# A change to a kernel

A Trainium2 kernel in raw Bass. Each change is traced through the code before it is run; then its result is given, and at the end why.

## The inputs

From the reference program:

~~~python
kernel_name = 'mk_adaln_d1_jaxref_r4_7e2388'
~~~

The reference program's inputs, by name, type and shape:

~~~text
L0_attn_query: float32 [4, 2048, 256]
L0_attn_Wq: float32 [256, 256]
L0_attn_Wk: float32 [256, 256]
L0_attn_Wv: float32 [256, 256]
L0_attn_Wo: float32 [256, 256]
L0_attn_lambda_q1: float32 [8]
L0_attn_lambda_k1: float32 [8]
L0_attn_lambda_q2: float32 [8]
L0_attn_lambda_k2: float32 [8]
L0_attn_subln_w: float32 [16]
L0_ffn_weight: float32 [256, 256]
L0_c: float32 [4, 256]
L0_wmod: float32 [256, 1536]
~~~

## The kernel

This version passes the check below. Parts that the changes do not touch are left out, as marked.

~~~python
from contextlib import ExitStack
import numpy as np
import concourse.bass as bass
from concourse import mybir
ALU = mybir.AluOpType
ACT = mybir.ActivationFunctionType
AX = mybir.AxisListType
F32 = mybir.dt.float32
BF16 = mybir.dt.bfloat16
P = 128
def wait_alone(eng, sem, value, passed):
    eng.wait_ge(sem, value)
    eng.sem_inc(passed, 1)
class Chain:
    def __init__(self, eng, sem, start, passed=None):
        self.eng, self.sem, self.start, self.count, self.passed = eng, sem, start, 0, passed
    def then(self, instruction):
        self.count += 1
        instruction.then_inc(self.sem, 1)
        self.eng.wait_ge(self.sem, self.start + self.count)
        if self.passed:
            self.eng.sem_inc(self.passed, 1)
def adaln_diff_attention(nc, x, wqT, wkT, wvT, woT, lq1, lk1, lq2, lk2, subln, wfT, cT, wmod, out):
    B, T, E = x.shape
    HD = lq1.shape[0]
    VD = 2 * HD
    NH = E // VD
    NS = 2 * NH
    NG = NS // 4
    CH = 512
    NC = T // CH
    NB = T // P
    BPC = CH // P
    EC = E // P
    PAIRS = 2
    SLOTS = 3
    PRING = 4
    LAG = 2
    VW = 32
    PARTS = 3
    UNITS = NC * NB
    BODY = 2 * UNITS
    SEGS = 2 * NC
    GP = NG // 2
# ... lines 45 to 48 left out
    BOX = NC + 1
    HEADROOM = 20.0
    MAX_SLACK = 80.0
    MAX_SIZE = 256.0
    LAMBDA_INIT = float(0.8 - 0.6 * np.exp(-0.3 * 12))
    SCALING = float(np.float32(HD ** -0.5))
# ... lines 55 to 63 stand in the diff
    v_scr = nc.dram_tensor("v_scr", [B, NG, P, NB, 2 * VW], F32, kind="Internal").ap()
    m_scr = nc.dram_tensor("m_scr", [B, PARTS, NS, T], BF16, kind="Internal").ap()
    attn_scr = nc.dram_tensor("attn_scr", [B, E, T], F32, kind="Internal").ap()
    mod_scr = nc.dram_tensor("mod_scr", [B, 6, E], F32, kind="Internal").ap()
    with ExitStack() as ctx:
        def sb(name, shape, dt=F32):
            return ctx.enter_context(nc.sbuf_tensor(name, shape, dt))
        def sem(name):
            return ctx.enter_context(nc.semaphore(name))
        ident = sb("ident", [P, P])
        ones = sb("ones", [P, P])
        neg_half = sb("neg_half", [P, 16])
        wq, wk, wv, wo, wf = (sb(f"w_{n}", [P, EC, E]) for n in ("q", "k", "v", "o", "f"))
# ... lines 77 to 86 left out
        w_low = sb("w_low", [P, EC, E])
# ... lines 88 to 94 left out
        queries = [sb(f"queries{i}", [P, PAIRS, T], BF16) for i in range(2)]
        values = [sb(f"values{i}", [P, NB, 2, VW]) for i in range(2)]
        probs = sb("probs", [P, PRING, PAIRS, 2, CH])
# ... lines 98 to 104 left out
        seg_ss = sb("seg_ss", [64, CH // 32])
# ... lines 106 to 111 left out
        a_cols = sb("a_cols", [P, 2, EC])
# ... lines 113 to 116 left out
        normed = sb("normed", [P, BPC, E])
        a_hT = sb("a_hT", [P, EC, CH])
        a_qk = sb("a_qk", [P, 4, CH])
        a_rest = sb("a_rest", [P, CH])
# ... lines 121 to 123 left out
        q_sign = sb("q_sign", [P, EC, 2, T], BF16)
        a_parts = sb("a_parts", [P, 4, PARTS, CH], BF16)
        a_v = sb("a_v", [P, NG, BPC, 2, VW])
        e_attn = sb("e_attn", [P, EC, CH])
        e_x = sb("e_x", [P, BPC, E])
        e_cols = sb("e_cols", [P, 2, EC])
        e_gate = sb("e_gate", [P, 2, E])
# ... lines 131 to 135 left out
        e_hT = sb("e_hT", [P, EC, CH])
        e_y = sb("e_y", [P, BPC, E])
        head_mask = sb("head_mask", [P, NS // EC])
        box_w = sb("box_w", [P, EC, 2, NS // EC, BOX], BF16)
        m_mean = sb("m_mean", [P, EC])
        m_size = sb("m_size", [P, 4, EC])
        m_slack = sb("m_slack", [P, NB * NS])
        m_crit = sb("m_crit", [P, 3])
# ... lines 144 to 150 stand in the diff
        pv = ps[:, 6, :]
        aux = ps[:, 7, :]
        sp_passed, pool_passed, pe_passed, dve_passed = (sem(f"{e}_passed") for e in ("sp", "pool", "pe", "dve"))
# ... lines 154 to 168 left out
        a_loaded = sem("a_loaded")
        a_var = sem("a_var")
        a_rstd_done = sem("a_rstd_done")
        a_normed = sem("a_normed")
        a_product = sem("a_product")
        a_evacuated = sem("a_evacuated")
        a_bounded = sem("a_bounded")
        a_split = sem("a_split")
# ... lines 177 to 183 stand in the diff
        e_var = sem("e_var")
        e_rstd_done = sem("e_rstd_done")
        e_normed = sem("e_normed")
        e_chain = sem("e_chain")
        e_stored = sem("e_stored")
        m_open = sem("m_open")
# ... lines 190 to 202 stand in the diff
        exp_done = sem("exp_done")
        pv_done = sem("pv_done")
        pv_read = sem("pv_read")
# ... lines 206 to 213 left out
        def _(sp):
# ... lines 215 to 218 left out
            for i, v in enumerate((lq1, lk1, lq2, lk2)):
                sp.dma_start(lam_in[:, i, :], v.rearrange("(o d) -> o d", o=1).broadcast_to([P, HD])).then_inc(small_loaded, DMA)
            sp.dma_start(subln_sb[:, :], subln.rearrange("(o d) -> o d", o=1).broadcast_to([64, VD])).then_inc(small_loaded, DMA)
            sp.wait_ge(mod_done, 1)
            sp.dma_start(mod_scr, mod_sb[:, :, :]).then_inc(mod_stored, DMA)
# ... lines 224 to 235 stand in the diff
                             a_parts[:, i, :, :]).then_inc(a_stored, DMA)
            def a_store_v(job, b, tc):
                sp.wait_ge(a_evacuated, (job + 1) * A_STEPS)
# ... lines 239 to 258 stand in the diff
                        at = 64 * half + HD * r
                        for tile, scr, part in ((queries[buf], q_scr, qp), (keys[buf], k_scr, kp)):
                            src = scr[bass.ds(b, 1), part, bass.ds(g * 4 * HD + half * 2 * HD, 2 * HD), :]
                            sp.dma_start(tile[at:at + HD, :, :], src.rearrange("o (s d) t -> d (o s) t", d=HD)).then_inc(loaded, DMA)
            def group_rows(b, g, buf):
                rows_of(b, g, buf, group_loaded[buf])
# ... lines 265 to 283 stand in the diff
                wait_alone(sp, m_flag_set, b + 1, sp_passed)
# ... lines 285 to 301 stand in the diff
                    after, before = (b + 1) % B, (b + B - 1) % B
# ... lines 303 to 308 stand in the diff
                            with sp.If(b < B - 1):
                                a_store_qk(body + NC, after, gp, 2 * (s - 1))
                                a_store_qk(body + NC, after, gp, 2 * (s - 1) + 1)
# ... lines 312 to 327 stand in the diff
                        if s == NC:
                            with sp.If(gp < GP - 1):
                                sp.wait_ge(pv_done, body * BODY + UNITS)
# ... lines 331 to 342 stand in the diff
            nc.gpsimd.memset(neg_half[:, :], -0.5).then_inc(consts_set, 1)
            nc.gpsimd.memset(ident[:, :], 0.0).then_inc(ident_set, 1)
# ... lines 345 to 359 left out
            nc.gpsimd.memset(a_v[:, :, :, :, VD:VD + 1], 1.0).then_inc(consts_set, 1)
            def a_power(job):
                pool.wait_ge(a_var, job + 1)
# ... lines 363 to 382 stand in the diff
                    ejob = (body + (B - 1) * GP) % (B * GP)
                    with pool.If(b < B - 1):
# ... lines 385 to 398 left out
        def _(act):
            act.wait_ge(small_loaded, 6 * DMA)
# ... lines 401 to 406 stand in the diff
                    act.wait_ge(scores_ready, body * (2 * BODY) + n + 1)
                    if n % PAIRS == 0 and u >= PRING:
                        act.wait_ge(pv_done, body * BODY + u - PRING + 1)
                    nc.scalar.activation(probs[:, u % PRING, n % PAIRS, :, :], slots[n % SLOTS], ACT.Exp).then_inc(exp_done, 1)
        @block.tensor
        def _(pe):
# ... lines 413 to 418 left out
            pe.wait_ge(w_sum_done, 1)
            pe.wait_ge(consts_set, 8)
# ... lines 421 to 465 stand in the diff
                    pe.wait_ge(exp_done, body * (2 * BODY) + n - SLOTS + 1)
                for half in range(2):
# ... lines 468 to 471 left out
            def weighted(body, u):
# ... lines 473 to 476 left out
                for pair in range(PAIRS):
                    for half in range(2):
                        j = 32 * (2 * pair + half)
                        last = nc.tensor.matmul(pv[j:j + VW, :], values[buf][:, blk, half, :], probs[:, u % PRING, pair, half, :],
                                                start=(blk == 0), stop=(blk == NB - 1))
# ... lines 482 to 507 stand in the diff
                            pe.wait_ge(m_reduced, (runs * NG + g) * (4 * NB) + n + 1)
                            for k in range(NC):
                                last = nc.tensor.matmul(ps[:, 4 * (n % 2) + k, :], queries[0][at:at + KQ, pair, blk * P:(blk + 1) * P],
# ... lines 511 to 521 stand in the diff
                    for u in range(BODY + LAG):
                        if u < BODY:
                            if u % UNITS == 0:
                                buf = u // UNITS
                                pe.wait_ge(group_loaded[buf], (body + 1) * (GROUP_LOADS * DMA))
                            for n in (PAIRS * u, PAIRS * u + 1):
# ... lines 528 to 535 stand in the diff
                            elif i < A_STEPS + E_STEPS:
                                with pe.If(b > 0):
# ... lines 538 to 544 stand in the diff
            link = Chain(dve, start_chain, 0)
# ... lines 546 to 573 left out
            link.then(V.tensor_tensor(wf[:, :, :], wf[:, :, :], w_low[:, :, :], ALU.subtract))
# ... lines 575 to 580 stand in the diff
                for n in range(BPC):
                    last = V.bn_stats(stats[:, n, :], src[:, n, :])
                link.then(last)
                dve.sem_inc(dve_passed, 1)
# ... lines 585 to 587 left out
                V.tensor_scalar(ve[:, :], moments[:, :, 1], EPS, None, ALU.add).then_inc(var_sem, 1)
                dve.wait_ge(rstd_sem, job + 1)
                for n in range(BPC):
# ... lines 591 to 597 stand in the diff
                wait_alone(dve, a_evacuated, job * A_STEPS + 3 + i, dve_passed)
                src, at = a_qk[:, i, :], bass.ds(tc, 1)
# ... lines 600 to 603 left out
                else:
                    V.tensor_reduce(box[:, c, 0, at], src, axis=AX.X, op=ALU.max)
                    V.tensor_reduce(box[:, c, 1, at], src, axis=AX.X, op=ALU.min)
# ... lines 607 to 634 stand in the diff
                V.tensor_tensor(dst[:, n0:n0 + 2, :], e_tmp[:, :, :], base[:, n0:n0 + 2, :], ALU.add).then_inc(e_evacuated, 1)
                wait_alone(dve, e_evacuated, job * E_STEPS + i + 1, dve_passed)
                if i == 1:
                    norm(link, e_x2, e_ve, e_rstd, e_var, e_rstd_done, job, e_normed)
            def segment(body, s):
# ... lines 640 to 660 left out
                for h in range(2):
                    q = slice(32 * h, 32 * h + 32)
                    last = V.scalar_tensor_tensor(seg_a[:, :, h * VD:(h + 1) * VD], seg_n[q, :, :], 1.0 - LAMBDA_INIT,
                                                  subln_sb[q, :].rearrange("p (o d) -> p o d", o=1).broadcast_to([32, NQ, VD]), ALU.mult, ALU.mult)
# ... lines 665 to 679 stand in the diff
                link.then(last)
# ... lines 681 to 684 left out
                last.then_inc(m_open, 1)
                for sign in range(2):
                    V.tensor_reduce(m_size[:, sign, :], box[:, :, sign, 0:NC], axis=AX.X, op=ALU.max, apply_absolute_value=True)
                link.then(V.tensor_reduce(m_size[:, 2, :], a_qabs[:, :, :], axis=AX.X, op=ALU.max))
# ... lines 689 to 704 stand in the diff
                    runs = dve.snap(exact_runs, min_val=0, max_val=B - 1)
                    with dve.Fori(0, NG) as g:
                        for n in range(4 * NB):
                            head, blk = n // NB, n % NB
# ... lines 709 to 738 stand in the diff
    from concourse.bass_utils import run_bass_kernel_spmd as _run
# ... lines 740 to 759 left out
~~~

## The check

Each version is built for the chip and then run in the instruction-level simulator with its race detector on. The run must end, and the outputs must be finite and agree with the reference within bounds. A version can fail by a data race, a semaphore race, a deadlock, NaN or inf, wrong values, a read of memory that it has not written, or a refusal by the build. The simulator fills memory that was never written with NaN and refuses most reads of bytes that still belong to an earlier tile.

## Change 1, to the kernel above

~~~diff
--- before.py
+++ after.py
@@ -55,9 +55,15 @@
     EPS = 1e-5
     A_STEPS, E_STEPS = 8, 6
     STEP_UNITS = [NB * (n // 2) + (9, 13)[n % 2] for n in range(A_STEPS + E_STEPS)]
-    S_LINKS, E_LINKS, M_LINKS = 7, 6, 14
+    M_STEPS = 8 + 1 + NC
+    M_GROUPS = {3: [0, 1, 2], 4: [3, 4, 5], 5: [6, 7, 8], 6: [9, 10, 11]}
+    M_UNITS = {NB * s + 10 + k: i for s, steps in M_GROUPS.items() for k, i in enumerate(steps)} | {NB * 6 + 14: 12}
+    S_LINKS, E_LINKS, P_LINKS = 7, 6, 4
+    M_LINKS = 2 + 4 + 8 + 1 + P_LINKS * NC
     GROUP_LOADS = 2 * 2 * len(QK_ROWS) + 2 + 1
     ROW_LOADS = 2 * 2 * len(QK_ROWS)
+    EXACT_LOADS = (NG + 1) * ROW_LOADS + 1 + 2
+    A_STORES = 4 + NG
     DMA = 16
     q_scr = nc.dram_tensor("q_scr", [B, PARTS, E, T], BF16, kind="Internal").ap()
     k_scr = nc.dram_tensor("k_scr", [B, PARTS, E, T], BF16, kind="Internal").ap()
@@ -144,7 +150,7 @@
         m_worst = sb("m_worst", [1, 1])
         m_flag = sb("m_flag", [1, 1], mybir.dt.int32)
         m_cols = sb("m_cols", [P, NB, NS])
-        m_rows = probs[0:NS, 0, :, :, :].rearrange("p a b t -> p (a b t)")
+        m_rows = w_low[0:NS, :, :].rearrange("p c f -> p (c f)")
         m_parts = wmod_sb[0:NS, :, :].rearrange("p c f -> p (c f)").bitcast(BF16).rearrange("p (i t) -> p i t", i=PARTS)
         ps = ctx.enter_context(nc.psum_tensor("ps", [P, 8, 512], F32))
         slots = [ps[:, 2 * s:2 * s + 2, :] for s in range(SLOTS)]
@@ -177,7 +183,12 @@
         a_pool_chain = sem("a_pool_chain")
         a_chain = sem("a_chain")
         a_stored = sem("a_stored")
+        a_cols_loaded = sem("a_cols_loaded")
+        a_head = sem("a_head")
+        a_rest_done = sem("a_rest_done")
+        a_middle = sem("a_middle")
         e_loaded = sem("e_loaded")
+        e_mod_loaded = sem("e_mod_loaded")
         e_open = sem("e_open")
         e_product = sem("e_product")
         e_evacuated = sem("e_evacuated")
@@ -190,13 +201,16 @@
         m_rows_loaded = sem("m_rows_loaded")
         m_scores = sem("m_scores")
         m_reduced = sem("m_reduced")
-        m_transposed = sem("m_transposed")
-        m_bounds = sem("m_bounds")
+        m_product = sem("m_product")
+        m_evacuated = sem("m_evacuated")
         m_crit_done = sem("m_crit_done")
-        m_crit_row = sem("m_crit_row")
         m_flag_set = sem("m_flag_set")
         m_chain = sem("m_chain")
         m_done = sem("m_done")
+        exact_product = sem("exact_product")
+        exact_evacuated = sem("exact_evacuated")
+        exact_chain = sem("exact_chain")
+        exact_done = sem("exact_done")
         m_stored = sem("m_stored")
         group_loaded = [sem(f"group_loaded{i}") for i in range(2)]
         scores_ready = sem("scores_ready")
@@ -224,12 +238,13 @@
             sp.wait_ge(mod_stored, DMA)
             def inside(value, most, why):
                 return nc.s_assert_within(value, 0, most, skip_runtime_bounds_check_because=why)
-            def a_loads(b, tc):
+            def a_load(b, tc):
                 sp.dma_start(a_x[:, :, :], x[bass.ds(b, 1), bass.ds(tc * CH, CH), :].rearrange("o (n p) e -> p (o n) e", p=P)).then_inc(a_loaded, DMA)
+            def a_columns(b):
                 for c in range(EC):
-                    sp.dma_start(a_cols[:, :, c], mod_scr[bass.ds(b, 1), 0:2, c * P:(c + 1) * P].rearrange("o k p -> p (o k)"), allow_slow_non_contiguous=True).then_inc(a_loaded, DMA)
+                    sp.dma_start(a_cols[:, :, c], mod_scr[bass.ds(b, 1), 0:2, c * P:(c + 1) * P].rearrange("o k p -> p (o k)"), allow_slow_non_contiguous=True).then_inc(a_cols_loaded, DMA)
             def a_store_qk(job, b, tc, i):
-                wait_alone(sp, a_split, job * 4 + i + 1, sp_passed)
+                wait_alone(sp, a_split, (job + 1) * 4 + i + 1, sp_passed)
                 dst = (q_scr, k_scr)[i // 2]
                 c = i % 2
                 sp.dma_start(dst[bass.ds(b, 1), :, c * P:(c + 1) * P, bass.ds(tc * CH, CH)].rearrange("o s p t -> p (o s) t"),
@@ -239,20 +254,20 @@
                 for g in range(NG):
                     sp.dma_start(v_scr[bass.ds(b, 1), g, :, bass.ds(tc * BPC, BPC), :].rearrange("o p n w -> p (o n) w"),
                                  a_v[:, g, :, :, :].rearrange("p n h w -> p n (h w)")).then_inc(a_stored, DMA)
-            def a_wait(job):
-                wait_alone(sp, a_stored, (job + 1) * (4 + NG) * DMA, sp_passed)
+            def a_wait(jobs):
+                wait_alone(sp, a_stored, (jobs + 1) * A_STORES * DMA, sp_passed)
             def e_loads(b, tc):
                 for c in range(EC):
                     sp.dma_start(e_attn[:, c, :], attn_scr[bass.ds(b, 1), c * P:(c + 1) * P, bass.ds(tc * CH, CH)].rearrange("o p t -> p (o t)")).then_inc(e_loaded, DMA)
                 sp.dma_start(e_x[:, :, :], x[bass.ds(b, 1), bass.ds(tc * CH, CH), :].rearrange("o (n p) e -> p (o n) e", p=P)).then_inc(e_loaded, DMA)
+            def e_modulation(b):
                 for c in range(EC):
-                    sp.dma_start(e_cols[:, :, c], mod_scr[bass.ds(b, 1), 3:5, c * P:(c + 1) * P].rearrange("o k p -> p (o k)"), allow_slow_non_contiguous=True).then_inc(e_loaded, DMA)
+                    sp.dma_start(e_cols[:, :, c], mod_scr[bass.ds(b, 1), 3:5, c * P:(c + 1) * P].rearrange("o k p -> p (o k)"), allow_slow_non_contiguous=True).then_inc(e_mod_loaded, DMA)
                 for i, kind in enumerate((2, 5)):
-                    sp.dma_start(e_gate[:, i, :], mod_scr[bass.ds(b, 1), kind, :].broadcast_to([P, E])).then_inc(e_loaded, DMA)
+                    sp.dma_start(e_gate[:, i, :], mod_scr[bass.ds(b, 1), kind, :].broadcast_to([P, E])).then_inc(e_mod_loaded, DMA)
             def e_store(job, b, tc):
                 sp.wait_ge(e_evacuated, (job + 1) * E_STEPS)
                 sp.dma_start(out[bass.ds(b, 1), bass.ds(tc * CH, CH), :].rearrange("o (n p) e -> p (o n) e", p=P), e_y[:, :, :]).then_inc(e_stored, DMA)
-                wait_alone(sp, e_stored, (job + 1) * DMA, sp_passed)
             def rows_of(b, g, buf, loaded):
                 for half in range(2):
                     for r, (qp, kp) in enumerate(QK_ROWS):
@@ -265,19 +280,33 @@
                 src = v_scr[bass.ds(b, 1), bass.ds(g, 1), :, :, :]
                 sp.dma_start(values[buf][:, :, :, :].rearrange("p n h w -> p n (h w)"),
                              src.rearrange("o u p n w -> p (o u n) w")).then_inc(group_loaded[buf], DMA)
-            def group_maxima(b, g, buf):
+            def maxima_rows(b, g, buf, loaded):
                 for half in range(2):
                     at = 64 * half + KQ
                     src = m_scr[bass.ds(b, 1), :, bass.ds(g * 4 + half * 2, 2), :]
-                    sp.dma_start(queries[buf][at:at + PARTS, :, :], src.rearrange("o i s t -> (o i) s t")).then_inc(group_loaded[buf], DMA)
+                    sp.dma_start(queries[buf][at:at + PARTS, :, :], src.rearrange("o i s t -> (o i) s t")).then_inc(loaded, DMA)
+            def group_maxima(b, g, buf):
+                maxima_rows(b, g, buf, group_loaded[buf])
+            def m_store(b, done, value, stored):
+                wait_alone(sp, done, value, sp_passed)
+                sp.dma_start(m_scr[bass.ds(b, 1), :, :, :].rearrange("o i s t -> s (o i) t"), m_parts[:, :, :]).then_inc(stored, DMA)
+            a_load(0, 0)
+            a_columns(0)
             with sp.Fori(0, NC) as tc:
-                a_loads(0, tc)
+                with sp.If(tc < NC - 1):
+                    sp.wait_ge(a_normed, tc + 1)
+                    a_load(0, inside(tc + 1, NC - 1, "inside If(tc < NC - 1)"))
+                a_wait(tc)
                 for i in range(4):
                     a_store_qk(tc, 0, tc, i)
                 a_store_v(tc, 0, tc)
-                a_wait(tc)
+            a_columns(1)
+            a_load(1, 0)
+            a_wait(NC)
             group_rows(0, 0, 0)
-            a_loads(1, 0)
+            m_store(0, m_done, 1, m_stored)
+            sp.wait_ge(m_stored, DMA)
+            group_maxima(0, 0, 0)
             exact_runs = sp.alloc_register("sp_exact_runs")
             sp.reg_mov(exact_runs, 0)
             with sp.Fori(0, B) as b:
@@ -285,17 +314,16 @@
                 exact = sp.value_load(m_flag[0:1, 0:1], min_val=0, max_val=1)
                 with sp.If(exact > 0):
                     runs = sp.snap(exact_runs, min_val=0, max_val=B - 1)
-                    wait_alone(sp, group_loaded[0], (b * GP + 1) * ((GROUP_LOADS) * DMA) - 2 * DMA, sp_passed)
+                    wait_alone(sp, group_loaded[0], (b * GP + 1) * (GROUP_LOADS * DMA), sp_passed)
                     with sp.Fori(0, NG) as g:
                         rows_of(b, g, 0, m_rows_loaded)
                         wait_alone(sp, m_scores, (runs * NG + g + 1) * (4 * NB), sp_passed)
                     rows_of(b, 0, 0, m_rows_loaded)
-                    wait_alone(sp, m_rows_loaded, (runs + 1) * ((NG + 1) * ROW_LOADS * DMA), sp_passed)
+                    m_store(b, exact_done, runs + 1, m_rows_loaded)
+                    wait_alone(sp, m_rows_loaded, (runs + 1) * (EXACT_LOADS * DMA) - 2 * DMA, sp_passed)
+                    maxima_rows(b, 0, 0, m_rows_loaded)
+                    wait_alone(sp, m_rows_loaded, (runs + 1) * (EXACT_LOADS * DMA), sp_passed)
                     sp.reg_add(exact_runs, exact_runs, 1)
-                sp.wait_ge(m_done, b + 1)
-                sp.dma_start(m_scr[bass.ds(b, 1), :, :, :].rearrange("o i s t -> s (o i) t"), m_parts[:, :, :]).then_inc(m_stored, DMA)
-                sp.wait_ge(m_stored, (b + 1) * DMA)
-                group_maxima(b, 0, 0)
                 with sp.Fori(0, GP) as gp:
                     body = b * GP + gp
                     ejob = (body + (B - 1) * GP) % (B * GP)
@@ -303,6 +331,8 @@
                     group_rows(b, gp * 2 + 1, 1)
                     group_maxima(b, gp * 2 + 1, 1)
                     with sp.If(b > 0):
+                        with sp.If(gp == 0):
+                            e_modulation(before)
                         e_loads(before, gp)
                     for s in range(SEGS):
                         if s in (1, 2):
@@ -312,16 +342,22 @@
                         if s == 3:
                             with sp.If(b < B - 1):
                                 a_store_v(body + NC, after, gp)
+                        if s == 6:
+                            with sp.If(b < B - 1):
+                                with sp.If(gp == GP - 1):
+                                    m_store(after, m_done, b + 2, m_stored)
+                                    sp.wait_ge(m_stored, (b + 2) * DMA)
+                                    group_maxima(after, 0, 0)
                         if s == 7:
                             with sp.If(b > 0):
                                 e_store(ejob, before, gp)
                             with sp.If(b < B - 1):
-                                a_wait(body + NC)
                                 with sp.If(gp < GP - 1):
-                                    a_loads(after, inside(gp + 1, NC - 1, "inside If(gp < GP - 1)"))
+                                    a_load(after, inside(gp + 1, NC - 1, "inside If(gp < GP - 1)"))
                             with sp.If(b < B - 2):
                                 with sp.If(gp == GP - 1):
-                                    a_loads((b + 2) % B, 0)
+                                    a_columns((b + 2) % B)
+                                    a_load((b + 2) % B, 0)
                         sp.wait_ge(seg_done, body * SEGS + s + 1)
                         sp.dma_start(attn_scr[bass.ds(b, 1), bass.ds((gp * 2 + s // NC) * 32, 32), (s % NC) * CH:(s % NC + 1) * CH].rearrange("o p t -> p (o t)"),
                                      seg_o[:, :]).then_inc(seg_stored, DMA)
@@ -331,12 +367,20 @@
                                 g = inside(gp * 2 + 2, NG - 1, "inside If(gp < GP - 1)")
                                 group_rows(b, g, 0)
                                 group_maxima(b, g, 0)
+                            with sp.If(b < B - 1):
+                                a_wait(body + NC + 1)
+                                with sp.If(gp == GP - 1):
+                                    sp.wait_ge(pv_done, body * BODY + UNITS)
+                                    group_rows(after, 0, 0)
                 wait_alone(sp, seg_stored, (b + 1) * (GP * SEGS * DMA), sp_passed)
-                with sp.If(b < B - 1):
-                    group_rows((b + 1) % B, 0, 0)
+            e_modulation(B - 1)
+            e_loads(B - 1, 0)
             with sp.Fori(0, NC) as tc:
-                e_loads(B - 1, tc)
+                with sp.If(tc < NC - 1):
+                    sp.wait_ge(e_evacuated, ((B - 1) * NC + tc) * E_STEPS + 2)
+                    e_loads(B - 1, inside(tc + 1, NC - 1, "inside If(tc < NC - 1)"))
                 e_store((B - 1) * NC + tc, B - 1, tc)
+            sp.wait_ge(e_stored, (B * NC + 1) * DMA)
         @block.gpsimd
         def _(pool):
             nc.gpsimd.memset(ones[:, :], 1.0).then_inc(consts_set, 1)
@@ -363,20 +407,31 @@
                 nc.gpsimd.tensor_tensor(a_rstd[:, :], a_ve[:, :], neg_half[:, 0:BPC], ALU.pow).then_inc(a_rstd_done, 1)
             def a_split_parts(job, i):
                 src = a_qk[:, i, :]
-                link = Chain(pool, a_pool_chain, job * 12 + i * 3, pool_passed)
+                link = Chain(pool, a_pool_chain, (job - NC) * 12 + i * 3, pool_passed)
                 wait_alone(pool, a_evacuated, job * A_STEPS + 3 + i, pool_passed)
+                if i == 0:
+                    wait_alone(pool, a_stored, (job + 1) * A_STORES * DMA, pool_passed)
                 link.then(nc.gpsimd.tensor_copy(a_parts[:, i, 0, :], src))
                 link.then(nc.gpsimd.tensor_tensor(a_rest[:, :], src, a_parts[:, i, 0, :], ALU.subtract))
                 link.then(nc.gpsimd.tensor_copy(a_parts[:, i, 1, :], a_rest[:, :]))
                 nc.gpsimd.tensor_tensor(a_parts[:, i, 2, :], a_rest[:, :], a_parts[:, i, 1, :], ALU.subtract).then_inc(a_split, 1)
-                wait_alone(pool, a_split, job * 4 + i + 1, pool_passed)
+                wait_alone(pool, a_split, (job + 1) * 4 + i + 1, pool_passed)
+            def a_split_with_scalar(job, i):
+                src = a_qk[:, i, :]
+                wait_alone(pool, a_head, job * 4 + i + 1, pool_passed)
+                nc.gpsimd.tensor_tensor(a_rest[:, :], src, a_parts[:, i, 0, :], ALU.subtract).then_inc(a_rest_done, 1)
+                wait_alone(pool, a_middle, job * 4 + i + 1, pool_passed)
+                nc.gpsimd.tensor_tensor(a_parts[:, i, 2, :], a_rest[:, :], a_parts[:, i, 1, :], ALU.subtract).then_inc(a_split, 1)
+                wait_alone(pool, a_split, (job + 1) * 4 + i + 1, pool_passed)
             def e_power(job):
                 pool.wait_ge(e_var, job + 1)
                 nc.gpsimd.tensor_tensor(e_rstd[:, :], e_ve[:, :], neg_half[:, 0:BPC], ALU.pow).then_inc(e_rstd_done, 1)
+            a_power(0)
             with pool.Fori(0, NC) as tc:
-                a_power(tc)
                 for i in range(4):
-                    a_split_parts(tc, i)
+                    a_split_with_scalar(tc, i)
+                with pool.If(tc < NC - 1):
+                    a_power(tc + 1)
             with pool.Fori(0, B) as b:
                 with pool.Fori(0, GP) as gp:
                     body = b * GP + gp
@@ -401,6 +456,14 @@
             nc.scalar.activation(c_exp[:, :, :], c_sb[:, :, :], ACT.Exp, scale=-1.0).then_inc(c_exp_done, 1)
             act.wait_ge(lam_sum_done, 1)
             nc.scalar.activation(lam_exp[:, :], lam_sum[:, :], ACT.Exp).then_inc(lam_exp_done, 1)
+            with act.Fori(0, NC) as tc:
+                for i in range(4):
+                    act.wait_ge(a_evacuated, tc * A_STEPS + 3 + i)
+                    if i == 0:
+                        act.wait_ge(a_stored, (tc + 1) * A_STORES * DMA)
+                    nc.scalar.activation(a_parts[:, i, 0, :], a_qk[:, i, :], ACT.Copy).then_inc(a_head, 1)
+                    act.wait_ge(a_rest_done, tc * 4 + i + 1)
+                    nc.scalar.activation(a_parts[:, i, 1, :], a_rest[:, :], ACT.Copy).then_inc(a_middle, 1)
             with act.Fori(0, B * GP) as body:
                 for n in range(2 * BODY):
                     u = n // PAIRS
@@ -421,45 +484,72 @@
             nc.tensor.matmul(ps[:, 3, 0:1], ones[:, :], w_sum[:, :], start=True, stop=True).then_inc(w_total, 1)
             pe.wait_ge(ident_set, 2)
             pe.wait_ge(setup_done, 1)
-            def transposes(src, c):
+            def transposes(src, c, bank):
                 for n in range(BPC):
-                    last = nc.tensor.transpose(aux[:, n * P:(n + 1) * P], src[:, n, c * P:(c + 1) * P], ident[:, :])
+                    last = nc.tensor.transpose(bank[:, n * P:(n + 1) * P], src[:, n, c * P:(c + 1) * P], ident[:, :])
                 return last
-            def token_products(hT, w, n0):
+            def token_products(hT, w, n0, bank):
                 for n in range(n0, n0 + 2):
                     for c in range(EC):
-                        last = nc.tensor.matmul(aux[:, (n - n0) * E:(n - n0 + 1) * E], hT[:, c, n * P:(n + 1) * P], w[:, c, :],
+                        last = nc.tensor.matmul(bank[:, (n - n0) * E:(n - n0 + 1) * E], hT[:, c, n * P:(n + 1) * P], w[:, c, :],
                                                 start=(c == 0), stop=(c == EC - 1))
                 return last
-            def a_step(job, i):
+            def a_step(job, i, banks=(aux, aux)):
+                bank = banks[i % 2]
                 if i == 0:
                     pe.wait_ge(a_normed, job + 1)
+                elif i <= 2 or banks[0] is banks[1]:
+                    pe.wait_ge(a_evacuated, job * A_STEPS + i)
                 else:
-                    pe.wait_ge(a_evacuated, job * A_STEPS + i)
+                    pe.wait_ge(a_evacuated, job * A_STEPS + i - 1)
                 if i < 2:
-                    last = transposes(normed, i)
+                    last = transposes(normed, i, bank)
                 elif i < 6:
                     w = (wq, wk)[(i - 2) // 2]
                     f = (i - 2) % 2
                     for c in range(EC):
-                        last = nc.tensor.matmul(aux, w[:, c, f * P:(f + 1) * P], a_hT[:, c, :], start=(c == 0), stop=(c == EC - 1))
+                        last = nc.tensor.matmul(bank, w[:, c, f * P:(f + 1) * P], a_hT[:, c, :], start=(c == 0), stop=(c == EC - 1))
                 else:
-                    last = token_products(a_hT, wv, (i - 6) * 2)
+                    last = token_products(a_hT, wv, (i - 6) * 2, bank)
                 last.then_inc(a_product, 1)
-            def e_step(job, i):
+            def e_step(job, i, banks=(aux, aux)):
+                bank = banks[i % 2]
+                behind = 0 if banks[0] is banks[1] else 1
                 if i == 0:
-                    pe.wait_ge(e_loaded, (job + 1) * 7 * DMA)
+                    pe.wait_ge(e_loaded, (job + 1) * 3 * DMA)
                     pe.wait_ge(e_open, job + 1)
-                else:
-                    pe.wait_ge(e_evacuated, job * E_STEPS + i)
+                elif i == 4:
+                    pe.wait_ge(e_evacuated, job * E_STEPS + 4)
+                elif i > behind:
+                    pe.wait_ge(e_evacuated, job * E_STEPS + i - behind)
                 if i < 2:
-                    last = token_products(e_attn, wo, i * 2)
+                    last = token_products(e_attn, wo, i * 2, bank)
                 elif i < 4:
                     pe.wait_ge(e_normed, job + 1)
-                    last = transposes(normed, i - 2)
+                    last = transposes(normed, i - 2, bank)
                 else:
-                    last = token_products(e_hT, wf, (i - 4) * 2)
+                    last = token_products(e_hT, wf, (i - 4) * 2, bank)
                 last.then_inc(e_product, 1)
+            def m_transposes(k):
+                for n in range(BPC):
+                    last = nc.tensor.transpose(aux[0:NS, n * P:(n + 1) * P], m_cols[:, k * BPC + n, :], ident[:, :])
+                return last
+            def m_step(m, i):
+                if i == 0:
+                    pe.wait_ge(m_open, m + 1)
+                if i < 8:
+                    for blk in (2 * i, 2 * i + 1):
+                        for c in range(EC):
+                            at = (blk % 2) * (NS * BOX) + c * (NS // EC) * BOX
+                            for sign in range(2):
+                                last = nc.tensor.matmul(aux[:, at:at + (NS // EC) * BOX], q_sign[:, c, sign, blk * P:(blk + 1) * P],
+                                                        box_w[:, c, sign, :, :].rearrange("p h k -> p (h k)"), start=(sign == 0), stop=(sign == 1))
+                elif i == 8:
+                    pe.wait_ge(m_crit_done, m + 1)
+                    last = nc.tensor.transpose(aux[0:1, 0:P], m_crit[:, 0:1], ident[:, :])
+                else:
+                    last = m_transposes(i - 9)
+                last.then_inc(m_product, 1)
             def scores(body, u, n):
                 buf, tc, blk = u // UNITS, u // NB % NC, u % NB
                 if n >= SLOTS:
@@ -482,26 +572,24 @@
                 last.then_inc(pv_done, 1)
             with pe.Fori(0, NC) as tc:
                 for i in range(A_STEPS):
-                    a_step(tc, i)
+                    a_step(tc, i, (aux, pv))
+                pe.wait_ge(a_evacuated, tc * A_STEPS + A_STEPS - 1)
+            pe.wait_ge(a_evacuated, NC * A_STEPS)
+            for i in range(M_STEPS):
+                if i > 0:
+                    pe.wait_ge(m_evacuated, i)
+                m_step(0, i)
             exact_runs = pe.alloc_register("pe_exact_runs")
             pe.reg_mov(exact_runs, 0)
             with pe.Fori(0, B) as b:
-                wait_alone(pe, m_open, b + 1, pe_passed)
-                for blk in range(NB):
-                    for c in range(EC):
-                        at = (blk % 2) * (NS * BOX) + c * (NS // EC) * BOX
-                        for sign in range(2):
-                            last = nc.tensor.matmul(ps[:, blk // 2, at:at + (NS // EC) * BOX], q_sign[:, c, sign, blk * P:(blk + 1) * P],
-                                                    box_w[:, c, sign, :, :].rearrange("p h k -> p (h k)"), start=(sign == 0), stop=(sign == 1))
-                last.then_inc(m_bounds, 1)
-                pe.wait_ge(m_crit_done, b + 1)
-                nc.tensor.transpose(ps[0:1, 0, 0:P], m_crit[:, 0:1], ident[:, :]).then_inc(m_crit_row, 1)
                 wait_alone(pe, m_flag_set, b + 1, pe_passed)
                 exact = pe.value_load(m_flag[0:1, 0:1], min_val=0, max_val=1)
                 with pe.If(exact > 0):
                     runs = pe.snap(exact_runs, min_val=0, max_val=B - 1)
+                    wait_alone(pe, m_evacuated, (b + 1) * M_STEPS, pe_passed)
+                    wait_alone(pe, pv_read, b * (GP * SEGS) + 1, pe_passed)
                     with pe.Fori(0, NG) as g:
-                        pe.wait_ge(m_rows_loaded, (runs * (NG + 1) + g + 1) * (ROW_LOADS * DMA))
+                        pe.wait_ge(m_rows_loaded, (runs * EXACT_LOADS + (g + 1) * ROW_LOADS) * DMA)
                         for n in range(4 * NB):
                             head, blk = n // NB, n % NB
                             pair, at = head // 2, 64 * (head % 2)
@@ -511,11 +599,13 @@
                                                         keys[0][at:at + KQ, pair, k * CH:(k + 1) * CH], start=True, stop=True)
                             last.then_inc(m_scores, 1)
                     wait_alone(pe, m_reduced, (runs + 1) * NG * (4 * NB) + 2, pe_passed)
+                    for k in range(NC):
+                        if k > 0:
+                            pe.wait_ge(exact_evacuated, runs * NC + k)
+                        m_transposes(k).then_inc(exact_product, 1)
+                    wait_alone(pe, exact_evacuated, (runs + 1) * NC, pe_passed)
+                    wait_alone(pe, m_rows_loaded, (runs + 1) * (EXACT_LOADS * DMA), pe_passed)
                     pe.reg_add(exact_runs, exact_runs, 1)
-                for blk in range(NB):
-                    last = nc.tensor.transpose(ps[0:NS, blk // BPC, (blk % BPC) * P:(blk % BPC + 1) * P], m_cols[:, blk, :], ident[:, :])
-                last.then_inc(m_transposed, 1)
-                wait_alone(pe, m_done, b + 1, pe_passed)
                 with pe.Fori(0, GP) as gp:
                     body = b * GP + gp
                     ejob = (body + (B - 1) * GP) % (B * GP)
@@ -528,8 +618,24 @@
                                 scores(body, u, n)
                         if u >= LAG:
                             weighted(body, u - LAG)
+                        if u in M_UNITS:
+                            i = M_UNITS[u]
+                            with pe.If(b < B - 1):
+                                with pe.If(gp == GP - 1):
+                                    if i > 0:
+                                        pe.wait_ge(m_evacuated, (b + 1) * M_STEPS + i)
+                                    if i in (0, 3):
+                                        pe.wait_ge(a_evacuated, (body + NC) * A_STEPS + (7 if i == 0 else 8))
+                                    if i in (3, 6, 9, 12):
+                                        with pe.If(b > 0):
+                                            pe.wait_ge(e_evacuated, ejob * E_STEPS + {3: 1, 6: 3, 9: 5, 12: 6}[i])
+                                    m_step(b + 1, i)
                         if u in STEP_UNITS:
                             i = STEP_UNITS.index(u)
+                            if i % 2 == 1 and i // 2 in M_GROUPS:
+                                with pe.If(b < B - 1):
+                                    with pe.If(gp == GP - 1):
+                                        pe.wait_ge(m_evacuated, (b + 1) * M_STEPS + M_GROUPS[i // 2][-1] + 1)
                             if i < A_STEPS:
                                 with pe.If(b < B - 1):
                                     a_step(body + NC, i)
@@ -538,7 +644,7 @@
                                     e_step(ejob, i - A_STEPS)
             with pe.Fori(0, NC) as tc:
                 for i in range(E_STEPS):
-                    e_step((B - 1) * NC + tc, i)
+                    e_step((B - 1) * NC + tc, i, (aux, pv))
         @block.vector
         def _(dve):
             V = nc.vector
@@ -575,6 +681,9 @@
             V.memset(e_open_t[:, :], 0.0).then_inc(pv_read, 1)
             link.then(V.memset(seg_r[:, :], 0.0))
             V.memset(seg_rc[:, :], 0.0).then_inc(m_reduced, 2)
+            V.memset(m_worst[:, :], 0.0).then_inc(a_split, 4)
+            V.memset(seg_ss[:, :], 0.0).then_inc(a_stored, A_STORES * DMA)
+            V.memset(m_size[:, 0, :], 0.0).then_inc(e_stored, DMA)
             V.memset(stats[:, 0, :], 0.0).then_inc(setup_done, 1)
             dve.wait_ge(setup_done, 1)
             def norm(link, src, ve, rstd, var_sem, rstd_sem, job, done):
@@ -591,7 +700,7 @@
                     last = V.tensor_scalar(normed[:, n, :], src[:, n, :], moments[:, n, 0:1], rstd[:, n:n + 1], ALU.subtract, ALU.mult)
                 last.then_inc(done, 1)
             def a_norm(job):
-                dve.wait_ge(a_loaded, (job + 1) * 3 * DMA)
+                dve.wait_ge(a_loaded, (job + 1) * DMA)
                 norm(Chain(dve, a_chain, job * 2), a_x, a_ve, a_rstd, a_var, a_rstd_done, job, a_normed)
             def a_bounds(job, i, tc):
                 c = i % 2
@@ -607,28 +716,39 @@
                     last = V.tensor_reduce(a_sum[:, c, at], src, axis=AX.X, op=ALU.add)
                 last.then_inc(a_bounded, 1)
                 wait_alone(dve, a_bounded, job * 4 + i + 1, dve_passed)
-            def a_evacuate(job, i, tc):
+            def a_evacuate(job, i, m, tc, banks=(aux, aux)):
+                bank = banks[i % 2]
+                if i == 0:
+                    wait_alone(dve, a_cols_loaded, (m + 1) * EC * DMA, dve_passed)
+                if 2 <= i < 6:
+                    wait_alone(dve, a_split, job * 4 + i - 1, dve_passed)
+                if i == 6:
+                    wait_alone(dve, a_stored, (job + 1) * A_STORES * DMA, dve_passed)
                 dve.wait_ge(a_product, job * A_STEPS + i + 1)
                 if i < 2:
-                    last = V.tensor_scalar(a_hT[:, i, :], aux, a_cols[:, 1, i:i + 1], a_cols[:, 0, i:i + 1], ALU.mult, ALU.add)
+                    last = V.tensor_scalar(a_hT[:, i, :], bank, a_cols[:, 1, i:i + 1], a_cols[:, 0, i:i + 1], ALU.mult, ALU.add)
                 elif i < 6:
-                    last = V.tensor_scalar(a_qk[:, i - 2, :], aux, SCALING if i < 4 else 1.0, None, ALU.mult)
+                    last = V.tensor_scalar(a_qk[:, i - 2, :], bank, SCALING if i < 4 else 1.0, None, ALU.mult)
                 else:
                     for n in range(2):
-                        last = V.tensor_copy(a_v[:, :, (i - 6) * 2 + n, :, 0:VD], aux[:, n * E:(n + 1) * E].rearrange("p (g h d) -> p g h d", g=NG, h=2))
+                        last = V.tensor_copy(a_v[:, :, (i - 6) * 2 + n, :, 0:VD], bank[:, n * E:(n + 1) * E].rearrange("p (g h d) -> p g h d", g=NG, h=2))
                 last.then_inc(a_evacuated, 1)
                 if 2 <= i < 6:
                     a_bounds(job, i - 2, tc)
-            def e_evacuate(job, i):
+            def e_evacuate(job, i, m, banks=(aux, aux)):
+                bank = banks[i % 2]
                 if i == 0:
-                    dve.wait_ge(e_loaded, (job + 1) * 7 * DMA)
+                    wait_alone(dve, e_loaded, (job + 1) * 3 * DMA, dve_passed)
+                    wait_alone(dve, e_mod_loaded, (m + 1) * 4 * DMA, dve_passed)
+                if i == 4:
+                    wait_alone(dve, e_stored, (job + 1) * DMA, dve_passed)
                     V.tensor_copy(e_open_t[:, :], e_cols[:, 0, 0:1]).then_inc(e_open, 1)
                 link = Chain(dve, e_chain, job * E_LINKS + (0, 1, 4, 4, 4, 5)[i])
                 dve.wait_ge(e_product, job * E_STEPS + i + 1)
-                two = aux.rearrange("p (n e) -> p n e", n=2)
+                two = bank.rearrange("p (n e) -> p n e", n=2)
                 n0 = (i % 2) * 2
                 if i in (2, 3):
-                    V.tensor_scalar(e_hT[:, i - 2, :], aux, e_cols[:, 1, i - 2:i - 1], e_cols[:, 0, i - 2:i - 1], ALU.mult, ALU.add).then_inc(e_evacuated, 1)
+                    V.tensor_scalar(e_hT[:, i - 2, :], bank, e_cols[:, 1, i - 2:i - 1], e_cols[:, 0, i - 2:i - 1], ALU.mult, ALU.add).then_inc(e_evacuated, 1)
                     return
                 gate, base, dst = (0, e_x, e_x2) if i < 2 else (1, e_x2, e_y)
                 link.then(V.tensor_tensor(e_tmp[:, :, :], two, e_gate[:, gate:gate + 1, :].broadcast_to([P, 2, E]), ALU.mult))
@@ -665,15 +785,9 @@
                 last.then_inc(s_chain_n, 1)
                 dve.wait_ge(s_chain_n, (body * SEGS + s) * 2 + 2)
                 V.transpose(seg_o[:, :], seg_a[:, :, :].rearrange("p c d -> p (c d)")).then_inc(seg_done, 1)
-            with dve.Fori(0, NC) as tc:
-                a_norm(tc)
-                for i in range(A_STEPS):
-                    a_evacuate(tc, i, tc)
-            exact_runs = dve.alloc_register("dve_exact_runs")
-            dve.reg_mov(exact_runs, 0)
-            with dve.Fori(0, B) as b:
-                HH = NS // EC
-                link = Chain(dve, m_chain, b * M_LINKS)
+            HH = NS // EC
+            def m_prepare(m):
+                link = Chain(dve, m_chain, m * M_LINKS, dve_passed)
                 link.then(V.tensor_reduce(m_mean[:, :], a_sum[:, :, :], axis=AX.X, op=ALU.add))
                 for sign in range(2):
                     last = V.tensor_scalar(box[:, :, sign, NC], m_mean[:, :], 1.0 / T, None, ALU.mult)
@@ -689,16 +803,49 @@
                 link.then(V.tensor_tensor(m_size[:, 3, :], m_size[:, 0, :], m_size[:, 1, :], ALU.max))
                 link.then(V.scalar_tensor_tensor(m_size[:, 0, :], m_size[:, 3, :], MAX_SLACK / MAX_SIZE, m_size[:, 2, :], ALU.mult, ALU.mult))
                 link.then(V.tensor_reduce(m_crit[:, 1:2], m_size[:, 0, :], axis=AX.X, op=ALU.max))
-                wait_alone(dve, m_bounds, b + 1, dve_passed)
-                bound = ps[:, :, 0:2 * NS * BOX].rearrange("p a (h k) -> p a h k", k=BOX)
-                cols = m_cols[:, :, :].rearrange("p (a i) h -> p a (i h)", i=2)
-                link.then(V.tensor_reduce(cols, bound[:, :, :, 0:NC], axis=AX.X, op=ALU.max))
-                link.then(V.tensor_tensor(m_slack[:, :].rearrange("p (a h) -> p a h", a=8), cols, bound[:, :, :, NC], ALU.subtract))
-                link.then(V.tensor_reduce(m_crit[:, 2:3], m_slack[:, :], axis=AX.X, op=ALU.max))
-                V.tensor_tensor(m_crit[:, 0:1], m_crit[:, 1:2], m_crit[:, 2:3], ALU.max).then_inc(m_crit_done, 1)
-                dve.wait_ge(m_crit_row, b + 1)
-                link.then(V.tensor_reduce(m_worst[:, :], ps[0:1, 0, 0:P], axis=AX.X, op=ALU.max))
-                V.tensor_scalar(m_flag[:, :], m_worst[:, :], MAX_SLACK, None, ALU.is_gt).then_inc(m_flag_set, 1)
+                return link
+            def m_evacuate(link, m, i):
+                wait_alone(dve, m_product, m * M_STEPS + i + 1, dve_passed)
+                if i < 8:
+                    bound = aux[:, 0:2 * NS * BOX].rearrange("p (h k) -> p h k", k=BOX)
+                    cols = m_cols[:, 2 * i:2 * i + 2, :].rearrange("p i h -> p (i h)")
+                    link.then(V.tensor_reduce(cols, bound[:, :, 0:NC], axis=AX.X, op=ALU.max))
+                    V.tensor_tensor(m_slack[:, i * 2 * NS:(i + 1) * 2 * NS], cols, bound[:, :, NC], ALU.subtract).then_inc(m_evacuated, 1)
+                    if i == 7:
+                        wait_alone(dve, m_evacuated, m * M_STEPS + 8, dve_passed)
+                        link.then(V.tensor_reduce(m_crit[:, 2:3], m_slack[:, :], axis=AX.X, op=ALU.max))
+                        V.tensor_tensor(m_crit[:, 0:1], m_crit[:, 1:2], m_crit[:, 2:3], ALU.max).then_inc(m_crit_done, 1)
+                elif i == 8:
+                    V.tensor_reduce(m_worst[:, :], aux[0:1, 0:P], axis=AX.X, op=ALU.max).then_inc(m_evacuated, 1)
+                    wait_alone(dve, m_evacuated, m * M_STEPS + 9, dve_passed)
+                    V.tensor_scalar(m_flag[:, :], m_worst[:, :], MAX_SLACK, None, ALU.is_gt).then_inc(m_flag_set, 1)
+                else:
+                    V.tensor_scalar(m_rows, aux[0:NS, :], -1.0, HEADROOM, ALU.mult, ALU.add).then_inc(m_evacuated, 1)
+                    wait_alone(dve, m_evacuated, m * M_STEPS + i + 1, dve_passed)
+                    maxima_parts(link, i - 9)
+                    if i == M_STEPS - 1:
+                        V.memset(m_mean[:, :], 0.0).then_inc(m_done, 1)
+            def maxima_parts(link, k):
+                at = slice(k * CH, (k + 1) * CH)
+                link.then(V.tensor_copy(m_parts[:, 0, at], m_rows))
+                link.then(V.tensor_tensor(m_rows, m_rows, m_parts[:, 0, at], ALU.subtract))
+                link.then(V.tensor_copy(m_parts[:, 1, at], m_rows))
+                link.then(V.tensor_tensor(m_parts[:, 2, at], m_rows, m_parts[:, 1, at], ALU.subtract))
+            a_norm(0)
+            with dve.Fori(0, NC) as tc:
+                for i in range(6):
+                    a_evacuate(tc, i, 0, tc, (aux, pv))
+                with dve.If(tc < NC - 1):
+                    a_norm(tc + 1)
+                for i in range(6, A_STEPS):
+                    a_evacuate(tc, i, 0, tc, (aux, pv))
+            link = m_prepare(0)
+            for i in range(M_STEPS):
+                m_evacuate(link, 0, i)
+            assert link.count == M_LINKS, link.count
+            exact_runs = dve.alloc_register("dve_exact_runs")
+            dve.reg_mov(exact_runs, 0)
+            with dve.Fori(0, B) as b:
                 wait_alone(dve, m_flag_set, b + 1, dve_passed)
                 exact = dve.value_load(m_flag[0:1, 0:1], min_val=0, max_val=1)
                 with dve.If(exact > 0):
@@ -709,30 +856,48 @@
                             shead = 2 * (head % 2) + head // 2
                             wait_alone(dve, m_scores, (runs * NG + g) * (4 * NB) + n + 1, dve_passed)
                             V.tensor_reduce(m_cols[:, blk, bass.ds(g * 4 + shead, 1)], ps[:, 4 * (n % 2):4 * (n % 2) + 4, :], axis=AX.XY, op=ALU.max).then_inc(m_reduced, 1)
+                    link = Chain(dve, exact_chain, runs * (P_LINKS * NC), dve_passed)
+                    wait_alone(dve, m_stored, (b + 1) * DMA, dve_passed)
+                    for k in range(NC):
+                        wait_alone(dve, exact_product, runs * NC + k + 1, dve_passed)
+                        V.tensor_scalar(m_rows, aux[0:NS, :], -1.0, HEADROOM, ALU.mult, ALU.add).then_inc(exact_evacuated, 1)
+                        wait_alone(dve, exact_evacuated, runs * NC + k + 1, dve_passed)
+                        maxima_parts(link, k)
+                    V.memset(m_mean[:, :], 0.0).then_inc(exact_done, 1)
+                    wait_alone(dve, exact_done, runs + 1, dve_passed)
                     dve.reg_add(exact_runs, exact_runs, 1)
-                dve.wait_ge(m_transposed, b + 1)
-                link.then(V.tensor_scalar(m_rows, ps[0:NS, 0:4, :].rearrange("p a b -> p (a b)"), -1.0, HEADROOM, ALU.mult, ALU.add))
-                link.then(V.tensor_copy(m_parts[:, 0, :], m_rows))
-                link.then(V.tensor_tensor(m_rows, m_rows, m_parts[:, 0, :], ALU.subtract))
-                link.then(V.tensor_copy(m_parts[:, 1, :], m_rows))
-                V.tensor_tensor(m_parts[:, 2, :], m_rows, m_parts[:, 1, :], ALU.subtract).then_inc(m_done, 1)
                 with dve.Fori(0, GP) as gp:
                     body = b * GP + gp
                     ejob = (body + (B - 1) * GP) % (B * GP)
                     with dve.If(b < B - 1):
                         a_norm(body + NC)
                     for s in range(SEGS):
+                        if s == 3:
+                            with dve.If(b < B - 1):
+                                with dve.If(gp == GP - 1):
+                                    link = m_prepare(b + 1)
                         for i in (2 * s, 2 * s + 1):
                             if i < A_STEPS:
                                 with dve.If(b < B - 1):
-                                    a_evacuate(body + NC, i, gp)
+                                    a_evacuate(body + NC, i, b + 1, gp)
                             elif i < A_STEPS + E_STEPS:
                                 with dve.If(b > 0):
-                                    e_evacuate(ejob, i - A_STEPS)
+                                    e_evacuate(ejob, i - A_STEPS, b - 1)
+                            if i % 2 == 0 and s in M_GROUPS:
+                                with dve.If(b < B - 1):
+                                    with dve.If(gp == GP - 1):
+                                        if s == 6:
+                                            wait_alone(dve, m_stored, (b + 1) * DMA, dve_passed)
+                                        for k in M_GROUPS[s]:
+                                            m_evacuate(link, b + 1, k)
+                            if i == 13:
+                                with dve.If(b < B - 1):
+                                    with dve.If(gp == GP - 1):
+                                        m_evacuate(link, b + 1, M_STEPS - 1)
                         segment(body, s)
             with dve.Fori(0, NC) as tc:
                 for i in range(E_STEPS):
-                    e_evacuate((B - 1) * NC + tc, i)
+                    e_evacuate((B - 1) * NC + tc, i, B - 1, (aux, pv))
 _OUTS = [((4, 2048, 256), "float32")]
 def kernel(**inputs):
     import concourse.bacc as _bacc
~~~

### Trace

1. Hunks in diff order.
 - Constants: M_STEPS, M_GROUPS, M_UNITS, P_LINKS, M_LINKS, EXACT_LOADS, A_STORES.
 - `m_rows` moves from `probs` to `w_low[0:NS]`.
 - New semaphores: a_cols_loaded, a_head, a_rest_done, a_middle, e_mod_loaded, m_product, m_evacuated and the exact_* set.
 - SP: a_loads and e_loads are each split in two, stores gain seeded counts, and m_store and maxima_rows appear. The maxima store for the next batch moves to s == 6, and group_rows(after, 0, 0) to s == 4.
 - Pool and ACT: the setup split of q and k is shared (a_split_with_scalar, `ACT.Copy`).
 - PE: `banks` alternates aux (bank 7) and pv (bank 6); m_step runs inside the bodies at M_UNITS.
 - DVE: seeds for a_split (4), a_stored (192 if NG is 8) and e_stored (16); new waits in a_evacuate and e_evacuate; m_prepare, m_evacuate, maxima_parts.

2. Sizes. The slices `(gp * 2 + s // NC) * 32` imply 32 rows per group, so VD = 16, HD = 8, NS = 32, NG = 8, GP = 4. NC = 4, NB = 16, EC = 2, BODY = 128. `w_low[0:32]` flattens to 512 columns, which matches `aux[0:NS, :]`. `m_parts` needs 3*2048 bf16 = 12288 bytes per partition, and its view is unchanged.

3. Does `assert link.count == M_LINKS` hold? M_LINKS = 2+4+8+1+16 = 31. m_prepare makes six links: mean, the box link, size 2, size 3, size 0, crit 1. Steps 0 to 7 add eight, step 7 adds one more for `m_crit[:, 2:3]`, and four chunks of four add sixteen. The total is 31.

4. Setup projection, job 0. PE i=0 uses aux, i=1 pv after a_evacuated 1, i=2 aux after 2, i=3 pv after 2, i=4 aux after 3. Bank pv was drained by evacuation 2 and aux by 3, so each bank is free when rewritten. At i=7 the wait is 6, and pv was drained at 6. Then `tc * A_STEPS + A_STEPS - 1` = 7 frees aux for job 1, whose i=1 waits for 9 and so frees pv.

5. Can the seeded counts be met by the wrong increments? The DVE adds 192 to a_stored and 4 to a_split before `setup_done`. SP's first q/k store waits for a_split 5, which needs a real split. a_wait(1) needs 384, that is the seed plus the 12 stores of job 0, and job 1's stores are issued only after it. The counts stay unambiguous.

6. The shared split. ACT writes a_parts[:, i, 0] and raises a_head; Pool writes a_rest and raises a_rest_done; ACT writes part 1 and raises a_middle; Pool writes part 2 and raises a_split. Pool rewrites a_rest only after the next a_head, which ACT issues after its own a_middle. DVE rewrites a_qk[i-2] after `a_split >= job*4 + i - 1`; job 1, i=2 asks for 5, which is split 0 of job 0. Both directions are guarded.

7. DVE a_norm(tc + 1) sits after i=5 and needs Pool's a_power(tc + 1), which follows four splits. Those need a_evacuated up to 6, already raised by i=5. SP's load of chunk tc+1 waits for a_normed tc+1, behind the waits of SP's earlier iterations. No cycle appears here.

8. Setup maxima. Steps 0 to 12 alternate: PE waits `m_evacuated >= i`, DVE waits `m_product >= i+1`. Products end at column 160+80+80 = 320, within the bank. Each start/stop group closes before the next opens, so the clearing of has_written bits over the whole bank, which the Trainium skill's PSUM page describes, does no harm.

9. Body b=0. E steps are off because of `pe.If(b > 0)` and `dve.If(b > 0)`. At gp=3 the PE order is step 6 at unit 57, M 0 to 2 at 58 to 60, step 7 at 61; the DVE order is prepare, evacuate 6, M 0 to 2, evacuate 7. M 12 is at unit 110, before DVE's segment(6). SP at s=6 waits m_done 2, raised by DVE before that segment. It runs through; m_parts is protected by `m_stored >= (b+1)*DMA`.

10. Body b=1, gp=0: body = 4, ejob = (4+12) % 16 = 0. SP issues e_modulation(0) (4 loads) and e_loads(0, 0) (3 loads), which agree with `3 * DMA` and `4 * DMA`. PE at unit 73 runs e_step(0, 0): `pe.wait_ge(e_loaded, 48)`, then `pe.wait_ge(e_open, job + 1)`, a wait for 1. Who raises e_open?

11. In e_evacuate the first block, `if i == 0:`, now holds only the two wait_alone lines. Then comes `if i == 4:` with `wait_alone(dve, e_stored, (job + 1) * DMA, dve_passed)`, and the retained line `V.tensor_copy(e_open_t[:, :], e_cols[:, 0, 0:1]).then_inc(e_open, 1)` stands at the same depth below it. The inserted condition has captured the copy, so e_open is raised at i = 4 and no longer at i = 0.

12. Following it: at s=4 the DVE calls e_evacuate(0, 0, 0). Both load waits pass, no copy is issued, and it reaches `dve.wait_ge(e_product, 1)`. e_product 1 comes from PE's e_step(0, 0), which stands at e_open >= 1. The copy that would raise e_open is in e_evacuate(0, 4), at s=6 of the same DVE stream. PE waits for DVE and DVE for PE.

13. Is there another source for e_open? The new seeds go to a_split, a_stored and e_stored, and the memset of e_open_t raises pv_read. Some setup lines are left out, but the old pairing of one increment per job with `job + 1` leaves no place for a seed there. Nothing printed breaks the cycle.

14. Remaining places, briefly. The e_stored seed of 16 agrees with (job+1)*DMA at i=4 and with (B*NC+1)*DMA at the end. group_rows(after, 0, 0) follows a_wait and `pv_done >= body*BODY + UNITS`, so buffer 0 is free. The tail E loop would meet the same e_open cycle.

15. Weighing. Setup and batch 0 show no race or missing write. The e_open cycle is met on every schedule at the first E step of batch 1, whatever the data. Forecast: the run stops with PE at e_open and DVE at e_product, a deadlock.

Verdict before the run: it deadlocks (chance of passing: 3 in 100).

### Result

The version deadlocked.

~~~text
DeadlockException: Deadlock detected!
simulate(): machine quiescent with 24 timeline(s) still parked — deadlock:
  Core 0: DVE waits for PE, PE waits for DVE.
  The program has branches, so an instruction said to be still to come may never run.
  Core 0: DVE is stuck at I-8102 (TensorTensor, kernel.py:754): e_product (Sem137) is 0 and must be >= 1. PE I-4916 (Matmult, kernel.py:494) would add 1, but comes 3 instructions after I-4913, where PE is stuck; 11 more instructions would add to it.
  Core 0: PE is stuck at I-4913 (Matmult, kernel.py:494): e_open (Sem136) is 0 and must be >= 1. DVE I-8390 (TensorCopy, kernel.py:745) would add 1, but comes 136 instructions after
~~~

## Trying a fix

Step 11 found the fault. The inserted `if i == 4:` took in the copy that raises `e_open`; hence PE at I-4913 sees 0 against 1, and DVE at I-8102 waits for `e_product`. A repair must signal at `i == 0`, after both load waits, and leave the `e_stored` wait at `i == 4`.

~~~diff
--- before.py
+++ after.py
@@ -741,7 +741,7 @@
                     wait_alone(dve, e_loaded, (job + 1) * 3 * DMA, dve_passed)
                     wait_alone(dve, e_mod_loaded, (m + 1) * 4 * DMA, dve_passed)
+                    V.tensor_copy(e_open_t[:, :], e_cols[:, 0, 0:1]).then_inc(e_open, 1)
                 if i == 4:
                     wait_alone(dve, e_stored, (job + 1) * DMA, dve_passed)
-                    V.tensor_copy(e_open_t[:, :], e_cols[:, 0, 0:1]).then_inc(e_open, 1)
                 link = Chain(dve, e_chain, job * E_LINKS + (0, 1, 4, 4, 4, 5)[i])
                 dve.wait_ge(e_product, job * E_STEPS + i + 1)
~~~

The copy now precedes the DVE's first wait for `e_product`, so PE's wait for `job + 1` is met once per job. It also follows the previous evacuations, which frees aux and, in the tail, pv for step 1. The seed of 16 lets job 0 pass its `e_stored` wait, and each later job needs only the preceding store. The risk is a race in batches 1 to 3 or in the overlapped tail, which the deadlock kept from running; the printed counts agree there. Chance of passing: 84 in 100.

The patched version passed the check.

The pass confirms that `e_open` was raised too late and that nothing hidden behind the deadlock fails this check; the patched version was not run on a chip. The patch cures the fault and gives up nothing: the `e_stored` wait stays at `i == 4`, so the overlap of the store with the next job's first steps remains.

## Why change 1 failed

Each engine runs its own stream in order, so an increment that another engine awaits has to stand before any wait in its own stream that only that engine's progress past the awaited point can meet. The rule comes from the code. Before the change, the copy under `i == 0` came ahead of the product wait in every job. A chip would hang too (not run): the Trainium skill's page on debugging hangs names unsatisfiable semaphore waits as a cause.

The trace in hindsight. The forecast was right, and by the real cause. Step 11 decided it, by seeing which branch the `e_open` copy had joined; step 12 followed both streams into the cycle.

Step 13 rested partly on left-out setup lines for the absence of a seed; the message settles it, since `e_open` is 0. Step 3 passes over a few left-out lines of `m_prepare`, but the version was built and run, so its assertion held. The patched version leaves the other lines of the change as they are, and its pass bears out step 14 on the seed of `e_stored`, as far as the simulator checks it.

To carry over. When an `if` is inserted above an existing line in a function called once per step, check which branch that line now belongs to, and whether any semaphore it raises is awaited by another engine at an earlier step.
